# Relative-position attention and low-rank expert feed-forward block with layer norms

A Trainium2 kernel in Tile, and a series of changes to it. Each change is traced through the code, then its result is given.

The kernel handles 16 batches of 1024 rows as 128 query blocks (`u`) of eight key chunks (`c`), one `fill` per step of the main loop. `qkv` normalises a block, projects it and stores q, k (each as a high and a low float16 half) and v in DRAM; `load_q`, `load_k` and `load_v` bring them back into `qa`, `qb`, `qc` and the `k` and `v` tiles. `fill` forms content and relative scores on TensorE and evacuates them into a `T` tile; `rowmax`, `redmax` and `chain` find the row maxima, an accumulating DMA in `shift` subtracts them, and `expo` and `attend` follow at a lag of 12 steps. `qkv`, `load_q` and `post` are generators that `advance()` moves on by one part per step, oldest first. Tile derives the semaphores from the written order of accesses, so a read is ordered after a write only when the write stands earlier in the code.

## The reference

~~~python
import numpy as np
import jax
import jax.numpy as jnp
def _softmax(x, axis=-1):
    return jax.nn.softmax(x, axis=axis)
def _gelu(x):
    return jax.nn.gelu(x, approximate=True)
def _silu(x):
    return jax.nn.silu(x)
def _sigmoid(x):
    return jax.nn.sigmoid(x)
def _layernorm(x, axis=-1, eps=1e-05):
    m = jnp.mean(x, axis=axis, keepdims=True)
    v = jnp.var(x, axis=axis, keepdims=True)
    return (x - m) / jnp.sqrt(v + eps)
def _scatter_add(tgt, idx, src, axis=0):
    return tgt.at[idx].add(src)
def _segment_sum(src, seg, n):
    return jax.ops.segment_sum(src, seg, n)
kernel_name = 'mk_sandwich_d1_jaxref_r4_c14b80'
def setup_inputs(seed: int=0):
    np.random.seed(seed)
    _w = jnp.asarray
    def _L0_attn_setup():
        import jax, jax.numpy as jnp
        import numpy as np
        D_MODEL = 256
        N_HEADS = 16
        HEAD_DIM = D_MODEL // N_HEADS
        MAX_LEN = 512
        BATCH = 2
        SEQ = 512
        key = jax.random.key(seed)
        ks = jax.random.split(key, 10)
        s = 1.0 / np.sqrt(D_MODEL)
        inp = {'x': jax.random.normal(ks[0], (BATCH, SEQ, D_MODEL), dtype=jnp.float32), 'Wq': jax.random.uniform(ks[1], (D_MODEL, D_MODEL), jnp.float32, -s, s), 'bq': jax.random.uniform(ks[2], (D_MODEL,), jnp.float32, -s, s), 'Wk': jax.random.uniform(ks[3], (D_MODEL, D_MODEL), jnp.float32, -s, s), 'bk': jax.random.uniform(ks[4], (D_MODEL,), jnp.float32, -s, s), 'Wv': jax.random.uniform(ks[5], (D_MODEL, D_MODEL), jnp.float32, -s, s), 'bv': jax.random.uniform(ks[6], (D_MODEL,), jnp.float32, -s, s), 'Wo': jax.random.uniform(ks[7], (D_MODEL, D_MODEL), jnp.float32, -s, s), 'bo': jax.random.uniform(ks[8], (D_MODEL,), jnp.float32, -s, s), 'rel_emb': jax.random.normal(ks[9], (MAX_LEN * 2 - 1, HEAD_DIM), dtype=jnp.float32)}
        return inp
    _L0_attn_in = _L0_attn_setup()
    def _L0_ffn_setup():
        import jax, jax.numpy as jnp
        import numpy as np
        B, S, D = (8, 1024, 256)
        E, R, K = (6, 16, 2)
        key = jax.random.key(seed)
        ks = jax.random.split(key, 9)
        sc = 0.02
        return {'x': jax.random.normal(ks[0], (B, S, D), jnp.float32), 'base_W': jax.random.normal(ks[1], (D, D), jnp.float32) * sc, 'base_b': jax.random.normal(ks[2], (D,), jnp.float32) * sc, 'shared_A': jax.random.normal(ks[3], (R, D), jnp.float32) * sc, 'shared_B': jax.random.normal(ks[4], (D, R), jnp.float32) * sc, 'routed_A': jax.random.normal(ks[5], (E, R, D), jnp.float32) * sc, 'routed_B': jax.random.normal(ks[6], (E, D, R), jnp.float32) * sc, 'router_W': jax.random.normal(ks[7], (E, D), jnp.float32) * sc, 'router_b': jax.random.normal(ks[8], (E,), jnp.float32) * sc}
    _L0_ffn_in = _L0_ffn_setup()
    _d = {'L0_attn_x': _L0_attn_in['x'], 'L0_attn_Wq': _L0_attn_in['Wq'], 'L0_attn_bq': _L0_attn_in['bq'], 'L0_attn_Wk': _L0_attn_in['Wk'], 'L0_attn_bk': _L0_attn_in['bk'], 'L0_attn_Wv': _L0_attn_in['Wv'], 'L0_attn_bv': _L0_attn_in['bv'], 'L0_attn_Wo': _L0_attn_in['Wo'], 'L0_attn_bo': _L0_attn_in['bo'], 'L0_attn_rel_emb': _L0_attn_in['rel_emb'], 'L0_ffn_base_W': _L0_ffn_in['base_W'], 'L0_ffn_base_b': _L0_ffn_in['base_b'], 'L0_ffn_shared_A': _L0_ffn_in['shared_A'], 'L0_ffn_shared_B': _L0_ffn_in['shared_B'], 'L0_ffn_routed_A': _L0_ffn_in['routed_A'], 'L0_ffn_routed_B': _L0_ffn_in['routed_B'], 'L0_ffn_router_W': _L0_ffn_in['router_W'], 'L0_ffn_router_b': _L0_ffn_in['router_b']}
    _x0 = _d['L0_attn_x']
    _d['L0_attn_x'] = jax.random.normal(jax.random.fold_in(jax.random.key(seed), 1), (16, 1024, 256), dtype=_x0.dtype)
    del _x0
    return _d
def reference(L0_attn_x, L0_attn_Wq, L0_attn_bq, L0_attn_Wk, L0_attn_bk, L0_attn_Wv, L0_attn_bv, L0_attn_Wo, L0_attn_bo, L0_attn_rel_emb, L0_ffn_base_W, L0_ffn_base_b, L0_ffn_shared_A, L0_ffn_shared_B, L0_ffn_routed_A, L0_ffn_routed_B, L0_ffn_router_W, L0_ffn_router_b):
    def _L0_attn_ref(x, Wq, bq, Wk, bk, Wv, bv, Wo, bo, rel_emb):
        import jax, jax.numpy as jnp
        import numpy as np
        D_MODEL = 256
        N_HEADS = 16
        HEAD_DIM = D_MODEL // N_HEADS
        MAX_LEN = 512
        BATCH = 2
        SEQ = 512
        B, L, _ = x.shape
        def lin(x, W, b):
            return jnp.einsum('bld,ed->ble', x, W) + b
        def split_heads(t):
            return t.reshape(B, L, N_HEADS, HEAD_DIM).transpose(0, 2, 1, 3)
        q = split_heads(lin(x, Wq, bq))
        k = split_heads(lin(x, Wk, bk))
        v = split_heads(lin(x, Wv, bv))
        r = jnp.arange(L)
        idx = r[None, :] - r[:, None] + (MAX_LEN - 1)
        rel = rel_emb[idx]
        qk = jnp.einsum('bhld,bhrd->bhlr', q, k) / np.sqrt(HEAD_DIM)
        qk = qk + jnp.einsum('bhld,lrd->bhlr', q, rel)
        att = jax.nn.softmax(qk, axis=-1)
        out = jnp.einsum('bhlr,bhrd->bhld', att, v)
        out = out.transpose(0, 2, 1, 3).reshape(B, L, D_MODEL)
        return lin(out, Wo, bo)
    def _L0_ffn_ref(x, base_W, base_b, shared_A, shared_B, routed_A, routed_B, router_W, router_b):
        import jax, jax.numpy as jnp
        import numpy as np
        B, S, D = (8, 1024, 256)
        E, R, K = (6, 16, 2)
        base_out = jax.lax.stop_gradient(jnp.einsum('bsi,oi->bso', x, base_W) + base_b)
        shared_out = jnp.einsum('bsr,or->bso', jnp.einsum('bsi,ri->bsr', x, shared_A), shared_B)
        logits = jnp.einsum('bsi,ei->bse', x, router_W) + router_b
        gate = jax.nn.softmax(logits, axis=-1)
        topk_w, topk_i = jax.lax.top_k(gate, K)
        sparse_w = jnp.sum(jax.nn.one_hot(topk_i, E, dtype=gate.dtype) * topk_w[..., None], axis=-2)
        sparse_w = sparse_w / (jnp.sum(sparse_w, axis=-1, keepdims=True) + 1e-06)
        h = jnp.einsum('bsi,eri->bser', x, routed_A)
        routed_outs = jnp.einsum('bser,eor->bseo', h, routed_B)
        routed_out = jnp.einsum('bseo,bse->bso', routed_outs, sparse_w)
        return base_out + shared_out + routed_out
    x = L0_attn_x
    x = x + _layernorm(_L0_attn_ref(_layernorm(x, axis=-1), L0_attn_Wq, L0_attn_bq, L0_attn_Wk, L0_attn_bk, L0_attn_Wv, L0_attn_bv, L0_attn_Wo, L0_attn_bo, L0_attn_rel_emb), axis=-1)
    x = x + _layernorm(_L0_ffn_ref(_layernorm(x, axis=-1), L0_ffn_base_W, L0_ffn_base_b, L0_ffn_shared_A, L0_ffn_shared_B, L0_ffn_routed_A, L0_ffn_routed_B, L0_ffn_router_W, L0_ffn_router_b), axis=-1)
    return x
_drawn_inputs = setup_inputs
def setup_inputs(seed=0):
    import zlib
    import numpy as np
    out = dict(_drawn_inputs(seed))
    spreads = {}
    factors = {}
    for name, (base, spread) in spreads.items():
        noise = np.random.default_rng([zlib.crc32(name.encode()), seed]).standard_normal(out[name].shape)
        drawn = base * np.exp(spread * noise) if base else spread * noise
        out[name] = jnp.asarray(drawn.astype(out[name].dtype))
    for name, factor in factors.items():
        out[name] = (out[name] * factor).astype(out[name].dtype)
    return out
~~~

## The kernel

This version passes the check below.

~~~python
import math
from contextlib import ExitStack
import concourse.bass as bass
import concourse.tile as tile
from concourse import bass_isa, mybir
from concourse.masks import make_identity
from concourse._compat import with_exitstack
F32 = mybir.dt.float32
F16 = mybir.dt.float16
I32 = mybir.dt.int32
AF = mybir.ActivationFunctionType
ALU = mybir.AluOpType
AX = mybir.AxisListType
PSUM = bass.MemoryType.PSUM
DRAM = bass.MemoryType.DRAM
P = 128
L = 1024
D = 256
H = 16
HD = 16
NJ = L // P
NC = L // P
VW = HD + 1
EXP_TOP = 14
XW = 2048
EW = XW + 8
WCAT = 374
TB = 13
LAG = 12
QOFF = 3
DVE_EVAC = (1, 6)
MANUAL = True
EPS = 1e-5
@with_exitstack
def tile_attn_ffn(
    ctx: ExitStack,
    tc: tile.TileContext,
    x: bass.AP,
    wq: bass.AP,
    wk: bass.AP,
    wqT: bass.AP,
    wkT: bass.AP,
    wvT: bass.AP,
    woT: bass.AP,
    bq: bass.AP,
    bk: bass.AP,
    bv: bass.AP,
    bo: bass.AP,
    eT: bass.AP,
    elast: bass.AP,
    wcatT: bass.AP,
    bcat: bass.AP,
    base_b: bass.AP,
    router_b: bass.AP,
    out: bass.AP,
):
    nc = tc.nc
    NB = x.shape[0]
    cst = ctx.enter_context(tc.tile_pool(name="cst", bufs=1))
    dram = ctx.enter_context(tc.tile_pool(name="dram", bufs=1, space=DRAM))
    ident = cst.tile([P, P], F32, tag="ident", name="ident")
    make_identity(nc, ident)
    sc = cst.tile([P, 8], F32, tag="sc", name="sc")
    mhalf = cst.tile([P, 8], F32, tag="mhalf", name="mhalf")
    nc.gpsimd.memset(mhalf[:], -0.5)
    tabA = cst.tile([P, EW], F16, tag="tabA", name="tabA")
    tabB = cst.tile([P, EW], F16, tag="tabB", name="tabB")
    mk = cst.tile([P, 2], F16, tag="mk", name="mk")
    def bcast(ap1, n):
        return bass.AP(ap1.tensor, ap1.offset, [[0, P], [1, n]])
    qs, ks, vs = [], [], []
    for b in range(NB):
        qs.append(dram.tile([2, NJ, D, P], F16, tag=f"qs{b}", name=f"qs{b}"))
        ks.append(dram.tile([2, NC + 3, D, P], F16, tag=f"ks{b}", name=f"ks{b}"))
        vs.append(dram.tile([L, H * VW], F32, tag=f"vs{b}", name=f"vs{b}"))
    wqs = cst.tile([P, 2, D], F32, tag="wqs", name="wqs")
    wks = cst.tile([P, 2, D], F32, tag="wks", name="wks")
    wvs = cst.tile([P, 2, D], F32, tag="wvs", name="wvs")
    wos = cst.tile([P, 2, D], F32, tag="wos", name="wos")
    wcs = cst.tile([P, 2, WCAT], F32, tag="wcs", name="wcs")
    bcs = cst.tile([112, D], F32, tag="bcs", name="bcs")
    bvb = cst.tile([P, D], F32, tag="bvb", name="bvb")
    bob = cst.tile([P, D], F32, tag="bob", name="bob")
    bbb = cst.tile([P, D], F32, tag="bbb", name="bbb")
    rbb = cst.tile([P, 6], F32, tag="rbb", name="rbb")
    bs = cst.tile([P, 6], F32, tag="bs", name="bs")
    es = dram.tile([2, 16, XW], F16, tag="es", name="es")
    gp = [cst.tile([P, 8], F32, tag=f"gp{i}", name=f"gp{i}") for i in range(2)]
    m2 = [cst.tile([P, 8], F32, tag=f"m2{i}", name=f"m2{i}") for i in range(2)]
    for i in range(2):
        nc.vector.memset(gp[i][:], -1.0)
        nc.vector.memset(m2[i][:], -2.0)
    with tc.tile_pool(name="init", bufs=1) as wp:
        wn = wp.tile([P, 4, D], F32, tag="wn", name="wn")
        bqk = wp.tile([P, 6], F32, tag="bqk", name="bqk")
        ef = wp.tile([P, XW // 8], F32, tag="ef", name="ef")
        nc.sync.dma_start(ef[:], eT.rearrange("d (s y) -> (d s) y", s=8))
        nc.sync.dma_start(wqs[:], wqT.rearrange("(c p) e -> p c e", p=P))
        nc.sync.dma_start(wks[:], wkT.rearrange("(c p) e -> p c e", p=P))
        nc.sync.dma_start(wn[:, 0:2, :], wq.rearrange("(c p) d -> p c d", p=P))
        nc.sync.dma_start(wn[:, 2:4, :], wk.rearrange("(c p) d -> p c d", p=P))
        with nc.allow_non_contiguous_dma("small vectors"):
            nc.sync.dma_start(bqk[:, 0:2], bq.rearrange("(c p) -> p c", p=P))
            nc.sync.dma_start(bqk[:, 2:4], bk.rearrange("(c p) -> p c", p=P))
            nc.sync.dma_start(bqk[:, 4:5], elast)
        nc.sync.dma_start(wvs[:], wvT.rearrange("(c p) e -> p c e", p=P))
        nc.sync.dma_start(bvb[:], bcast(bv, D))
        nc.sync.dma_start(wos[:], woT.rearrange("(c p) e -> p c e", p=P))
        nc.sync.dma_start(wcs[:], wcatT.rearrange("(c p) e -> p c e", p=P))
        nc.sync.dma_start(bcs[:], bcat)
        nc.sync.dma_start(bob[:], bcast(bo, D))
        nc.sync.dma_start(bbb[:], bcast(base_b, D))
        nc.sync.dma_start(rbb[:], bcast(router_b, 6))
        bnd = wp.tile([P, 8], F32, tag="bnd", name="bnd")
        nc.vector.tensor_reduce(bnd[:, 0:4], wn[:], AX.X, ALU.add, apply_absolute_value=True)
        ab = wp.tile([P, 4], F32, tag="ab", name="ab")
        nc.vector.tensor_reduce(ab[:], bqk[:, 0:4].unsqueeze(2), AX.X, ALU.add, apply_absolute_value=True)
        nc.vector.scalar_tensor_tensor(bnd[:, 0:4], bnd[:, 0:4], 16.0, ab[:], ALU.mult, ALU.add)
        nc.vector.tensor_reduce(bnd[:, 4:5], ef[:], AX.X, ALU.max, apply_absolute_value=True)
        bm = wp.tile([P, 2], F32, tag="bm", name="bm")
        nc.vector.tensor_tensor(bm[:, 0:1], bnd[:, 0:1], bnd[:, 1:2], ALU.max)
        nc.vector.tensor_tensor(bm[:, 1:2], bnd[:, 2:3], bnd[:, 3:4], ALU.max)
        nc.vector.scalar_tensor_tensor(bm[:, 1:2], bm[:, 1:2], 0.25, bnd[:, 4:5], ALU.mult, ALU.add)
        bx = wp.tile([P, 2], F32, tag="bx", name="bx")
        nc.gpsimd.partition_all_reduce(bx[:], bm[:], P, bass_isa.ReduceOp.max)
        nc.vector.tensor_scalar_max(bx[:], bx[:], 2.0 ** -100)
        bi = wp.tile([P, 2], I32, tag="bi", name="bi")
        nc.vector.tensor_single_scalar(bi[:], bx[:].bitcast(I32), 23, ALU.logical_shift_right)
        si = wp.tile([P, 4], I32, tag="si", name="si")
        nc.vector.tensor_scalar(si[:, 0:2], bi[:], -1, 127 + EXP_TOP + 126, ALU.mult, ALU.add)
        nc.vector.tensor_scalar(si[:, 2:4], bi[:], -(EXP_TOP - 1), None, ALU.add)
        nc.vector.tensor_single_scalar(si[:], si[:], 23, ALU.logical_shift_left)
        sf = si[:].bitcast(F32)
        nc.vector.tensor_copy(sc[:, 0:2], sf[:, 0:2])
        nc.vector.tensor_tensor(sc[:, 2:3], sf[:, 2:3], sf[:, 3:4], ALU.mult)
        nc.vector.tensor_single_scalar(sc[:, 3:4], sc[:, 1:2], 0.25, ALU.mult)
        sq, sk, ds, sk4 = sc[:, 0:1], sc[:, 1:2], sc[:, 2:3], sc[:, 3:4]
        nc.vector.tensor_scalar(ef[:], ef[:], sk, None, ALU.mult)
        eh = wp.tile([P, 2, XW // 8], F16, tag="eh", name="eh")
        nc.vector.tensor_copy(eh[:, 0, :], ef[:])
        nc.vector.tensor_tensor(eh[:, 1, :], ef[:], eh[:, 0, :], ALU.subtract)
        nc.sync.dma_start(es[:].rearrange("t d (s y) -> (d s) t y", s=8), eh[:])
        nc.vector.memset(tabA[:, 0:8], 0.0)
        nc.vector.memset(tabB[:, 0:8], 0.0)
        for tab, rows in ((tabA, ((0, 1), (1, 1), (0, 1), (0, 2), (1, 2), (0, 2), (0, 0), (1, 0))),
                          (tabB, ((0, 3), (1, 3), (0, 3), (0, 7), (1, 7), (0, 7), (0, 0), (0, 4)))):
            for g, (hl, sh) in enumerate(rows):
                nc.sync.dma_start(tab[16 * g:16 * g + 16, sh:sh + XW], es[hl])
        nc.vector.tensor_scalar(wks[:], wks[:], sk4, None, ALU.mult)
        nc.vector.tensor_scalar(wqs[:], wqs[:], sq, None, ALU.mult)
        nc.vector.tensor_scalar(bs[:, 0:2], bqk[:, 0:2], sq, None, ALU.mult)
        nc.vector.tensor_scalar(bs[:, 2:4], bqk[:, 2:4], sk4, None, ALU.mult)
        for i in (4, 5):
            nc.vector.scalar_tensor_tensor(bs[:, i:i + 1], bqk[:, 4:5], sk, bs[:, i - 2:i - 1], ALU.mult, ALU.add)
        mf = wp.tile([P, 4], F32, tag="mf", name="mf")
        for i, (lo_, hi_) in enumerate(((0, 48), (96, 112), (48, 96), (112, 128))):
            nc.vector.tensor_reduce(mf[:, i:i + 1], ident[:, lo_:hi_], AX.X, ALU.add)
        for i in range(2):
            nc.vector.tensor_tensor(mk[:, i:i + 1], mf[:, 2 * i:2 * i + 1], mf[:, 2 * i + 1:2 * i + 2], ALU.add)
    tp = ctx.enter_context(tc.tile_pool(name="tp", bufs=TB))
    kp = ctx.enter_context(tc.tile_pool(name="kp", bufs=8))
    qp = ctx.enter_context(tc.tile_pool(name="qp", bufs=1))
    wp = ctx.enter_context(tc.tile_pool(name="wp", bufs=1))
    psd = ctx.enter_context(tc.tile_pool(name="psd", bufs=2, space=PSUM))
    psa = ctx.enter_context(tc.tile_pool(name="psa", bufs=1, space=PSUM))
    psm = ctx.enter_context(tc.tile_pool(name="psm", bufs=2, space=PSUM))
    psc = ctx.enter_context(tc.tile_pool(name="psc", bufs=1, space=PSUM))
    qc = [qp.tile([96, 2, 8, P], F16, tag=f"qc{i}", name=f"qc{i}") for i in range(2)]
    qa = [qp.tile([P, 32, 3, H], F16, tag=f"qa{i}", name=f"qa{i}") for i in range(2)]
    qb = [qp.tile([P, 16, 4, H], F16, tag=f"qb{i}", name=f"qb{i}") for i in range(2)]
    av = psa.tile([P, 512], F32, tag="av", name="av")
    nc.vector.memset(av[:], 0.0)
    for i in range(2):
        nc.gpsimd.memset(qc[i][:], 0.0)
        nc.gpsimd.memset(qa[i][:], 0.0)
        nc.gpsimd.memset(qb[i][:], 0.0)
    nms = dram.tile([NB * NJ, 2048], F32, tag="nms", name="nms")
    NU = NB * NJ
    def ln_stats(src, tag):
        st = wp.tile([P, 6], F32, tag=tag + "st", name=tag + "st", bufs=2)
        mv = wp.tile([P, 2], F32, tag=tag + "mv", name=tag + "mv", bufs=2)
        rs = wp.tile([P, 1], F32, tag=tag + "rs", name=tag + "rs", bufs=2)
        nc.vector.bn_stats(st[:], src[:])
        nc.vector.bn_aggr(mv[:], st[:])
        nc.gpsimd.tensor_scalar(rs[:], mv[:, 1:2], EPS, None, ALU.add)
        nc.gpsimd.tensor_tensor(rs[:], rs[:], mhalf[:, 0:1], ALU.pow)
        return mv, rs
    def ln_apply(dst, src, st):
        mv, rs = st
        nc.vector.tensor_scalar(dst, src, mv[:, 0:1], rs[:], ALU.subtract, ALU.mult)
    def transposed(src, tag):
        pt = psm.tile([P, 512], F32, tag="pm", name="pt")
        for dc in range(2):
            nc.tensor.transpose(pt[:, dc * P:(dc + 1) * P], src[:, dc * P:(dc + 1) * P], ident[:])
        dst = wp.tile([P, 2, P], F32, tag="w", name=tag, bufs=6)
        nc.scalar.copy(dst[:].rearrange("p c k -> p (c k)"), pt[:, 0:2 * P])
        return dst
    def qkv(u):
        b, j = divmod(u, NJ)
        xt = wp.tile([P, D], F32, tag="xt", name="xt", bufs=2)
        nc.sync.dma_start(xt[:], x[b, j * P:(j + 1) * P, :])
        yield
        st = ln_stats(xt, "a")
        yield
        ht = wp.tile([P, D], F32, tag="w", name="ht", bufs=6)
        ln_apply(ht[:], xt[:], st)
        yield
        hT = transposed(ht, "hT")
        yield
        pm = psm.tile([P, 512], F32, tag="pm", name="pq")
        for i, w in enumerate((wqs, wqs, wks, wks)):
            et = i % 2
            for dc in range(2):
                nc.tensor.matmul(pm[:, i * P:(i + 1) * P], w[:, dc, et * P:(et + 1) * P], hT[:, dc, :],
                                 start=(dc == 0), stop=(dc == 1))
        n = 6 if j >= 5 else 4
        hi = wp.tile([P, 6, P], F16, tag="hi", name="hi")
        lo = wp.tile([P, 6, P], F16, tag="lo", name="lo")
        for i in range(n):
            cols = slice((i - i // 4 * 2) * P, (i - i // 4 * 2 + 1) * P)
            nc.scalar.activation(hi[:, i, :], pm[:, cols], AF.Identity, bias=bs[:, i:i + 1])
            nc.vector.scalar_tensor_tensor(lo[:, i, :], pm[:, cols], bs[:, i:i + 1], hi[:, i, :],
                                           ALU.add, ALU.subtract)
        yield
        for hl, tl in ((0, hi), (1, lo)):
            for i, dst in ((0, qs[b][hl, j]), (2, ks[b][hl, j]), (4, ks[b][hl, j + 3] if j >= 5 else None)):
                if dst is not None:
                    dv = dst.rearrange("(d c h) l -> c h d l", d=HD, c=2)
                    for cc in range(2):
                        nc.sync.dma_start(dv[cc], tl[:, i + cc, :])
        pm = psm.tile([P, 512], F32, tag="pm", name="pv")
        for dc in range(2):
            nc.tensor.matmul(pm[:, 0:D], hT[:, dc, :], wvs[:, dc, :], start=(dc == 0), stop=(dc == 1))
        vt = wp.tile([P, H, VW], F32, tag="vt", name="vt")
        nc.gpsimd.memset(vt[:, :, HD:VW], 1.0)
        nc.vector.tensor_tensor(vt[:, :, 0:HD], pm[:, 0:D].rearrange("p (h d) -> p h d", d=HD),
                                bvb[:].rearrange("p (h d) -> p h d", d=HD), ALU.add)
        yield
        nc.sync.dma_start(vs[b][j * P:(j + 1) * P, :], vt[:].rearrange("p h w -> p (h w)"))
    KT, VT, TT, AC, MQ = {}, {}, {}, {}, {}
    def load_k(b, c, far=False):
        t = kp.tile([96, 8, P], F16, tag="kf" if far else "k", name="k", bufs=2 if far else 8)
        src = ks[b][:, c + 3 * far].rearrange("s (d par h) r -> s par d h r", par=2, d=HD)
        for par in range(2):
            for g, hl in ((0, 0), (1, 1), (2, 0)):
                nc.sync.dma_start(t[48 * par + 16 * g:48 * par + 16 * g + 16, :, :], src[hl, par])
        KT[b, c, far] = t
    def load_v(b, c):
        t = kp.tile([P, H * VW], F32, tag="v", name="v")
        nc.sync.dma_start(t[:], vs[b][c * P:(c + 1) * P, :])
        VT[b, c] = t
    def load_q(u):
        b, j = divmod(u, NJ)
        i = u % 2
        src = qs[b][:, j].rearrange("s (d par h) l -> s par d h l", par=2, d=HD)
        q1 = qp.tile([P, H, P], F16, tag="q1", name="q1")
        for g, hl in enumerate((0, 0, 1, 0, 0, 1, 0, 0)):
            nc.sync.dma_start(q1[16 * g:16 * g + 16, :, :], src[hl].rearrange("par d h l -> d par h l"))
        for par in range(2):
            for g, hl in ((0, 0), (1, 0), (2, 1)):
                rows = slice(48 * par + 16 * g, 48 * par + 16 * g + 16)
                nc.sync.dma_start(qc[i][rows, par, :, :], src[hl, par])
        yield
        m96 = mk[0:96].unsqueeze(1).unsqueeze(3)
        for r in range(2):
            nc.gpsimd.tensor_tensor(
                qa[i][0:96, :, 1 + r, :], q1[0:96].rearrange("p h (x t) -> p t x h", t=4)[:, 1 + r],
                mk[0:96, r:r + 1].unsqueeze(2).to_broadcast([96, 32, H]), ALU.mult)
            yield
        for r in range(2):
            nc.gpsimd.tensor_tensor(
                qb[i][0:96, :, 2 + r, :], q1[0:96].rearrange("p h (x t) -> p t x h", t=8)[:, 3 + 4 * r],
                mk[0:96, r:r + 1].unsqueeze(2).to_broadcast([96, 16, H]), ALU.mult)
        nc.gpsimd.tensor_copy(qa[i][96:P, :, 0, :], q1[96:P].rearrange("p h (x t) -> p t x h", t=4)[:, 0])
        yield
        for g in (6, 7):
            nc.sync.dma_start(q1[16 * g:16 * g + 16, :, :], src[1].rearrange("par d h l -> d par h l"))
        yield
        for r in range(2):
            nc.gpsimd.tensor_tensor(
                qb[i][96:P, :, r, :], q1[96:P].rearrange("p h (x t) -> p t x h", t=8)[:, 4 * r],
                mk[96:P, r:r + 1].unsqueeze(2).to_broadcast([32, 16, H]), ALU.mult)
    def fill(u, c):
        b, j = divmod(u, NJ)
        i = u % 2
        T = tp.tile([P, H, P], F32, tag="T", name="T")
        far = c - j >= 5
        k = KT[b, c, far]
        for hb in range(2):
            ps = psd.tile([P, 2, 512], F32, tag="ps", name="ps")
            for qq in range(2):
                l32 = 2 * hb + qq
                bank = ps[:, qq, :]
                bl = bank.rearrange("p (l h) -> p l h", h=H)
                for g in range(0 if far else 4):
                    G = 4 * l32 + g
                    x0 = P * c - P * j - 8 * G + 1023
                    for a in range(2):
                        nc.tensor.matmul(bl[:, 8 * g + 4 * a:8 * g + 4 * a + 3], tabA[:, x0 - 4 * a:x0 - 4 * a + P],
                                         qa[i][:, 2 * G + a], start=(g == 0 and a == 0), stop=False,
                                         skip_group_check=True)
                    o = bl[:, 8 * g:8 * g + 8]
                    o = bass.AP(o.tensor, o.offset, [o.ap[0], [3 * H, 2], [4 * H, 2], [1, H]])
                    nc.tensor.matmul(o, tabB[:, x0:x0 + P], qb[i][:, G], start=False, stop=False,
                                     skip_group_check=True)
                bv_ = bank.rearrange("p (l a hp) -> p hp a l", l=32, a=2)
                for hp in range(8):
                    nc.tensor.matmul(bv_[:, hp], k[:, hp, :], qc[i][:, :, hp, 32 * l32:32 * l32 + 32],
                                     start=(far and hp == 0), stop=(hp == 7), skip_group_check=True)
            dstv = T[:, :, 64 * hb:64 * hb + 64].rearrange("p h l -> p l h")
            srcv = ps[:].rearrange("p q (l h) -> p (q l) h", h=H)
            if hb == 1 and c in DVE_EVAC:
                nc.vector.tensor_copy(dstv, srcv)
            else:
                nc.scalar.copy(dstv, srcv)
        TT[u, c] = T
    def rowmax(u, c):
        tf = TT[u, c][:].rearrange("p h l -> p (h l)")
        if c == 1:
            AC[u] = wp.tile([P, 2048], F32, tag="acc", name="acc")
            nc.vector.tensor_tensor(AC[u][:], TT[u, 0][:].rearrange("p h l -> p (h l)"), tf, ALU.max)
        elif 1 < c < NC - 1:
            nc.vector.tensor_tensor(AC[u][:], AC[u][:], tf, ALU.max)
    def redmax(u, last):
        mq = wp.tile([P, 64], F32, tag=f"mq{last}", name="mq")
        src = TT[u, NC - 1][:].rearrange("p h l -> p (h l)") if last else AC.pop(u)[:]
        nc.vector.tensor_reduce(mq[:], src.rearrange("p (b k) -> p b k", k=32), AX.X, ALU.max,
                                apply_transpose=True)
        MQ[u, last] = mq
        if last:
            nc.vector.tensor_tensor(mq[:], mq[:], MQ.pop((u, 0))[:], ALU.max)
    def chain(u):
        mq = MQ.pop((u, 1))
        pm = psm.tile([P, 512], F32, tag="pm", name="pm")
        nc.tensor.transpose(pm[0:64, 0:P], mq[:], ident[:])
        nm = wp.tile([64, 32], F32, tag="nm", name="nm")
        nc.vector.tensor_reduce(nm[:], pm[0:64, 0:P].rearrange("p (a j) -> p j a", j=32), AX.X, ALU.max,
                                negate=True)
        row = nms[u, :]
        nc.sync.dma_start(row.rearrange("(b j) -> b j", j=32), nm[:])
    def shift(u, c):
        row = nms[u, :]
        src = bass.AP(row.tensor, row.offset, [[0, P], [1, 2048]])
        nc.gpsimd.dma_start(TT[u, c][:].rearrange("p h l -> p (h l)"), src, accum_op=ALU.add)
    def expo(u, c):
        tf = TT[u, c][:].rearrange("p h l -> p (h l)")
        nc.scalar.activation(tf, tf, AF.Exp, scale=ds)
    def attend(u, c):
        T = TT.pop((u, c))
        v = VT[u // NJ, c]
        for s in range(4):
            for jj in range(4):
                h = 4 * s + jj
                hh = 8 * (h % 2) + h // 2
                nc.tensor.matmul(av[32 * jj:32 * jj + VW, s * P:(s + 1) * P], v[:, h * VW:(h + 1) * VW],
                                 T[:, hh, :], start=(c == 0 and s == 0), stop=(c == NC - 1 and s == 3),
                                 skip_group_check=True)
    def post(u):
        b, j = divmod(u, NJ)
        avs = wp.tile([P, 512], F32, tag="avs", name="avs")
        nc.vector.tensor_copy(avs[:], av[:])
        yield
        pm = psm.tile([P, 512], F32, tag="pm", name="pf")
        for s in range(4):
            nc.tensor.transpose(pm[:, s * P:(s + 1) * P], avs[:, s * P:(s + 1) * P], ident[:])
        pv = pm[:].rearrange("p (h w) -> p h w", w=32)
        rc = wp.tile([P, H], F32, tag="rc", name="rc")
        nc.vector.reciprocal(rc[:], pv[:, :, HD])
        ot = wp.tile([P, D], F32, tag="w", name="ot", bufs=6)
        nc.vector.tensor_tensor(ot[:].rearrange("p (h d) -> p h d", d=HD), pv[:, :, 0:HD],
                                rc[:].unsqueeze(2).to_broadcast([P, H, HD]), ALU.mult)
        yield
        oT = transposed(ot, "oT")
        xo = wp.tile([P, D], F32, tag="w", name="xo", bufs=6)
        nc.sync.dma_start(xo[:], x[b, j * P:(j + 1) * P, :])
        yield
        pm = psm.tile([P, 512], F32, tag="pm", name="po")
        for dc in range(2):
            nc.tensor.matmul(pm[:, 0:D], oT[:, dc, :], wos[:, dc, :], start=(dc == 0), stop=(dc == 1))
        y = wp.tile([P, D], F32, tag="w", name="y", bufs=6)
        nc.vector.tensor_tensor(y[:], pm[:, 0:D], bob[:], ALU.add)
        st = ln_stats(y, "b")
        yield
        ln_apply(y[:], y[:], st)
        x1 = wp.tile([P, D], F32, tag="x1", name="x1", bufs=2)
        nc.gpsimd.tensor_tensor(x1[:], xo[:], y[:], ALU.add)
        yield
        st = ln_stats(x1, "c")
        yield
        h2 = wp.tile([P, D], F32, tag="w", name="h2", bufs=6)
        ln_apply(h2[:], x1[:], st)
        yield
        gT = transposed(h2, "gT")
        yield
        pc = psc.tile([P, 512], F32, tag="pc", name="pc")
        for dc in range(2):
            nc.tensor.matmul(pc[:, 0:WCAT], gT[:, dc, :], wcs[:, dc, :], start=(dc == 0), stop=False,
                             skip_group_check=True)
        g = gp[u % 2]
        sm = wp.tile([P, 32], F32, tag="sm", name="sm")
        lg, ge, nmx, ssum = sm[:, 0:6], sm[:, 8:14], sm[:, 14:15], sm[:, 15:16]
        nc.vector.tensor_tensor(lg, pc[:, D + 112:WCAT], rbb[:], ALU.add)
        nc.vector.tensor_reduce(nmx, lg, AX.X, ALU.max, negate=True)
        nc.scalar.activation(ge, lg, AF.Exp, bias=nmx, accum_out=ssum)
        yield
        nc.vector.reciprocal(ssum, ssum)
        nc.vector.tensor_scalar(g[:, 0:6], ge, ssum, None, ALU.mult)
        m8, rp, w6 = sm[:, 16:24], sm[:, 24:32], sm[:, 0:6]
        nc.vector.max(m8, g[:])
        nc.vector.tensor_copy(m2[u % 2][:, 0:2], m8[:, 0:2])
        nc.vector.match_replace(rp, m2[u % 2][:], g[:], 0.0)
        nc.vector.tensor_tensor(w6, g[:, 0:6], rp[:, 0:6], ALU.subtract)
        nc.vector.tensor_reduce(ssum, w6, AX.X, ALU.add)
        nc.vector.tensor_scalar(ssum, ssum, 1e-6, None, ALU.add)
        nc.vector.reciprocal(ssum, ssum)
        hs = wp.tile([P, 7, 16], F32, tag="hs", name="hs")
        nc.scalar.copy(hs[:, 0, :], pc[:, D:D + 16])
        nc.vector.scalar_tensor_tensor(hs[:, 1:7, :], pc[:, D + 16:D + 112].rearrange("p (e r) -> p e r", r=16),
                                       ssum, w6.unsqueeze(2).to_broadcast([P, 6, 16]), ALU.mult, ALU.mult)
        yield
        pt = psm.tile([P, 512], F32, tag="pm", name="ph")
        nc.tensor.transpose(pt[0:112, 0:P], hs[:].rearrange("p e r -> p (e r)"), ident[:])
        hsT = wp.tile([112, P], F32, tag="hsT", name="hsT")
        nc.scalar.copy(hsT[:], pt[0:112, 0:P])
        yield
        nc.tensor.matmul(pc[:, 0:D], hsT[:], bcs[:], start=False, stop=True, skip_group_check=True)
        y2 = wp.tile([P, D], F32, tag="w", name="y2", bufs=6)
        nc.vector.tensor_tensor(y2[:], pc[:, 0:D], bbb[:], ALU.add)
        st = ln_stats(y2, "d")
        yield
        ln_apply(y2[:], y2[:], st)
        nc.gpsimd.tensor_tensor(y2[:], x1[:], y2[:], ALU.add)
        yield
        nc.sync.dma_start(out[b, j * P:(j + 1) * P, :], y2[:])
    NS = NU * NC
    live = []
    def advance():
        for g in list(live):
            if next(g, live) is live:
                live.remove(g)
    def drive(g):
        live.append(g)
    with tc.manual_schedule() if MANUAL else ExitStack():
        for t in range(NJ + 1):
            if t < NJ:
                drive(qkv(t))
            advance()
            if t == 6:
                for _ in load_q(0):
                    pass
            if t >= 6:
                load_k(0, t - 6)
        for s in range(NS + LAG + 2 * NC + 12):
            if LAG <= s < NS + LAG:
                expo(*divmod(s - LAG, NC))
            if s >= LAG + NC and (s - LAG) % NC == 0 and (s - LAG) // NC <= NU:
                g = post((s - LAG) // NC - 1)
                next(g)
                drive(g)
            if 1 <= s <= NS:
                u, c = divmod(s - 1, NC)
                rowmax(u, c)
                if c == NC - 2:
                    pass
                if c == NC - 1:
                    redmax(u, 1)
            if s < NS:
                u, c = divmod(s, NC)
                fill(u, c)
                if c == NC - 1:
                    redmax(u, 0)
            if s >= NC and s % NC == 0 and s // NC <= NU:
                chain(s // NC - 1)
            advance()
            if LAG <= s < NS + LAG:
                attend(*divmod(s - LAG, NC))
            if s < NS:
                b, j = divmod(u, NJ)
                if c == 1 and u + 1 < NU:
                    drive(load_q(u + 1))
                if c == QOFF and u + NJ < NU:
                    drive(qkv(u + NJ))
                if b == 0 and j == 0 and c + 3 < NC:
                    load_k(0, c + 3)
                s1 = s + 4
                u1, c1 = divmod(s1, NC)
                if u1 < NU and c1 - u1 % NJ >= 5:
                    load_k(u1 // NJ, c1, True)
                if s >= 3:
                    u1, c1 = divmod(s - 3, NC)
                    if u1 % NJ == NJ - 1 and u1 + 1 < NU:
                        load_k(u1 // NJ + 1, c1)
            elif s == NS:
                pass
            if s >= LAG - 4:
                u2, c2 = divmod(s - LAG + 4, NC)
                if u2 < NU and u2 % NJ == 0:
                    load_v(u2 // NJ, c2)
            if NC + 1 <= s < NS + NC + 1:
                shift(*divmod(s - NC - 1, NC))
def layout(**i):
    import numpy as np
    a = {k: np.asarray(v) for k, v in i.items()}
    g = lambda n: a["L0_attn_" + n]
    f = lambda n: a["L0_ffn_" + n]
    r = g("rel_emb")
    ext = np.concatenate([r[511:1023], r, np.repeat(r[1022:1023], 513, axis=0)], axis=0)
    pe = np.arange(256).reshape(8, 2, 16).transpose(1, 0, 2).reshape(256)
    ra = f("routed_A").reshape(96, 256)
    rb = f("routed_B").transpose(0, 2, 1).reshape(96, 256)
    d = dict(
        x=g("x"), wq=g("Wq")[pe], wk=g("Wk")[pe], wqT=g("Wq").T[:, pe], wkT=g("Wk").T[:, pe], wvT=g("Wv").T, woT=g("Wo").T,
        bq=g("bq")[pe], bk=g("bk")[pe], bv=g("bv"), bo=g("bo"),
        eT=ext.T, elast=np.tile(r[1022], 8).reshape(128, 1),
        wcatT=np.concatenate([f("base_W"), f("shared_A"), ra, f("router_W")], axis=0).T,
        bcat=np.concatenate([f("shared_B").T, rb], axis=0),
        base_b=f("base_b"), router_b=f("router_b"),
    )
    return {k: np.ascontiguousarray(v) for k, v in d.items()}
def kernel(**inputs):
    import concourse.bacc as _bacc
    from concourse.bass_utils import run_bass_kernel_spmd as _run
    nc = _bacc.Bacc("TRN2", target_bir_lowering=False, num_devices=1)
    arrays, args = {}, []
    for name, a in layout(**inputs).items():
        arrays[f"in_{name}_dram"] = a
        args.append(nc.dram_tensor(f"in_{name}_dram", a.shape, mybir.dt.from_np(a.dtype), kind="ExternalInput").ap())
    shape = arrays["in_x_dram"].shape
    args.append(nc.dram_tensor("out_0_dram", shape, F32, kind="ExternalOutput").ap())
    with tile.TileContext(nc, schedule_with_timeline_sim=True) as tc:
        tile_attn_ffn(tc, *args)
    r = _run(nc, [arrays], core_ids=[0])
    return r.results[0]["out_0_dram"]
~~~

## The check

Each version is built for the chip and then run in the instruction-level simulator with its race detector on. The run must end, and the outputs must be finite and agree with the reference within bounds. A version can fail by a data race (a PSUM bank conflict among them), a semaphore race, a deadlock, NaN or inf, wrong values, a read of memory that it has not written, or a refusal by the build. The simulator fills memory that was never written with NaN and refuses most reads of bytes that still belong to an earlier tile. Tile gives a tile its slot at its first write; tiles of one tag take their slots in the order in which the code first writes them, while other ready work may be reordered; a deadlock over slots is found when the kernel is built.

## Change 1, to the kernel above

~~~diff
--- before.py
+++ after.py
@@ -486,8 +486,8 @@
                 u1, c1 = divmod(s1, NC)
                 if u1 < NU and c1 - u1 % NJ >= 5:
                     load_k(u1 // NJ, c1, True)
-                if s >= 3:
-                    u1, c1 = divmod(s - 3, NC)
+                if s >= 1:
+                    u1, c1 = divmod(s - 1, NC)
                     if u1 % NJ == NJ - 1 and u1 + 1 < NU:
                         load_k(u1 // NJ + 1, c1)
             elif s == NS:
~~~

The change issues `load_k` for the next batch one step after the `fill` of the same chunk in the last query block, instead of three steps after it. Two things are to be checked: whether `qkv` has written every chunk of `ks` before `load_k` reads it, and whether each `k` slot has had its last read by `fill` when the new tile takes it.

`qkv(u + NJ)` is driven at `c == QOFF`, after that step's `advance()`, so its first part runs one step later, and its `ks` DMAs stand in the sixth part. For `qkv(15)` the drive is at step 59, the six parts run at steps 60 to 65, and `ks[1][hl, 7]` is written at step 65. `load_k(1, c1)` now comes at step 57 + c1. Chunk 6 is read at step 63 and was written by `qkv(14)` at step 57. Chunk 7 is read at step 64, when `advance()` has run only the fifth part of `qkv(15)`, the `hi` and `lo` arithmetic. Its DMAs stand in the code before any write of those rows, so Tile can only order the write after them.

The tag `k` has eight slots. `fill(7, c)` at step 56 + c is the last reader of `KT[0, c, False]`, and the new tile's first write comes at step 57 + c, so the slots hold. What `load_k(1, 7)` fetches is DRAM that nothing has written, which the simulator fills with NaN.

Verdict: it produces NaN or inf.

Result: the version produced NaN or inf.

~~~text
NonfiniteError: ks1_75 has 16384 nan elements, 100%
~~~

## Change 2, to the kernel above

~~~diff
--- before.py
+++ after.py
@@ -28,6 +28,7 @@
 TB = 13
 LAG = 12
 QOFF = 3
+QW = 2
 DVE_EVAC = (1, 6)
 MANUAL = True
 EPS = 1e-5
@@ -142,8 +143,8 @@
         nc.sync.dma_start(es[:].rearrange("t d (s y) -> (d s) t y", s=8), eh[:])
         nc.vector.memset(tabA[:, 0:8], 0.0)
         nc.vector.memset(tabB[:, 0:8], 0.0)
-        for tab, rows in ((tabA, ((0, 1), (1, 1), (0, 1), (0, 2), (1, 2), (0, 2), (0, 0), (1, 0))),
-                          (tabB, ((0, 3), (1, 3), (0, 3), (0, 7), (1, 7), (0, 7), (0, 0), (0, 4)))):
+        for tab, rows in ((tabA, ((0, 1), (1, 1), (0, 1), (0, 2), (0, 2), (1, 2), (0, 0), (1, 0))),
+                          (tabB, ((0, 3), (1, 3), (0, 3), (0, 7), (0, 7), (1, 7), (0, 0), (0, 4)))):
             for g, (hl, sh) in enumerate(rows):
                 nc.sync.dma_start(tab[16 * g:16 * g + 16, sh:sh + XW], es[hl])
         nc.vector.tensor_scalar(wks[:], wks[:], sk4, None, ALU.mult)
@@ -197,8 +198,9 @@
         return dst
     def qkv(u):
         b, j = divmod(u, NJ)
-        xt = wp.tile([P, D], F32, tag="xt", name="xt", bufs=2)
+        xt = wp.tile([P, D], F32, tag="xt", name="xt", bufs=3)
         nc.sync.dma_start(xt[:], x[b, j * P:(j + 1) * P, :])
+        yield
         yield
         st = ln_stats(xt, "a")
         yield
@@ -219,6 +221,8 @@
         for i in range(n):
             cols = slice((i - i // 4 * 2) * P, (i - i // 4 * 2 + 1) * P)
             nc.scalar.activation(hi[:, i, :], pm[:, cols], AF.Identity, bias=bs[:, i:i + 1])
+        for i in range(n):
+            cols = slice((i - i // 4 * 2) * P, (i - i // 4 * 2 + 1) * P)
             nc.vector.scalar_tensor_tensor(lo[:, i, :], pm[:, cols], bs[:, i:i + 1], hi[:, i, :],
                                            ALU.add, ALU.subtract)
         yield
@@ -242,8 +246,8 @@
         t = kp.tile([96, 8, P], F16, tag="kf" if far else "k", name="k", bufs=2 if far else 8)
         src = ks[b][:, c + 3 * far].rearrange("s (d par h) r -> s par d h r", par=2, d=HD)
         for par in range(2):
-            for g, hl in ((0, 0), (1, 1), (2, 0)):
-                nc.sync.dma_start(t[48 * par + 16 * g:48 * par + 16 * g + 16, :, :], src[hl, par])
+            nc.sync.dma_start(t[32 * par:32 * par + 32], src[:, par])
+        nc.sync.dma_start(t[64:96], src[0])
         KT[b, c, far] = t
     def load_v(b, c):
         t = kp.tile([P, H * VW], F32, tag="v", name="v")
@@ -254,27 +258,32 @@
         i = u % 2
         src = qs[b][:, j].rearrange("s (d par h) l -> s par d h l", par=2, d=HD)
         q1 = qp.tile([P, H, P], F16, tag="q1", name="q1")
-        for g, hl in enumerate((0, 0, 1, 0, 0, 1, 0, 0)):
-            nc.sync.dma_start(q1[16 * g:16 * g + 16, :, :], src[hl].rearrange("par d h l -> d par h l"))
+        qrow = qs[b][:, j].rearrange("s (d f) l -> s d (f l)", d=HD)
+        def rep(hl, n):
+            return bass.AP(qrow.tensor, qrow[hl].offset, [[0, n]] + list(qrow[hl].ap))
+        q1f = q1[:].rearrange("p h l -> p (h l)")
+        nc.sync.dma_start(q1f[0:32], rep(0, 2))
+        nc.sync.dma_start(q1f[32:64], rep(1, 2))
+        nc.sync.dma_start(q1f[64:128], rep(0, 4))
         for par in range(2):
-            for g, hl in ((0, 0), (1, 0), (2, 1)):
-                rows = slice(48 * par + 16 * g, 48 * par + 16 * g + 16)
-                nc.sync.dma_start(qc[i][rows, par, :, :], src[hl, par])
-        yield
-        m96 = mk[0:96].unsqueeze(1).unsqueeze(3)
+            sp = src[0, par]
+            nc.sync.dma_start(qc[i][32 * par:32 * par + 32, par, :, :],
+                              bass.AP(sp.tensor, sp.offset, [[0, 2]] + list(sp.ap)))
+            nc.sync.dma_start(qc[i][64 + 16 * par:80 + 16 * par, par, :, :], src[1, par])
+        for _ in range(QW):
+            yield
         for r in range(2):
             nc.gpsimd.tensor_tensor(
                 qa[i][0:96, :, 1 + r, :], q1[0:96].rearrange("p h (x t) -> p t x h", t=4)[:, 1 + r],
                 mk[0:96, r:r + 1].unsqueeze(2).to_broadcast([96, 32, H]), ALU.mult)
-            yield
+        yield
         for r in range(2):
             nc.gpsimd.tensor_tensor(
                 qb[i][0:96, :, 2 + r, :], q1[0:96].rearrange("p h (x t) -> p t x h", t=8)[:, 3 + 4 * r],
                 mk[0:96, r:r + 1].unsqueeze(2).to_broadcast([96, 16, H]), ALU.mult)
         nc.gpsimd.tensor_copy(qa[i][96:P, :, 0, :], q1[96:P].rearrange("p h (x t) -> p t x h", t=4)[:, 0])
         yield
-        for g in (6, 7):
-            nc.sync.dma_start(q1[16 * g:16 * g + 16, :, :], src[1].rearrange("par d h l -> d par h l"))
+        nc.sync.dma_start(q1f[96:128], rep(1, 2))
         yield
         for r in range(2):
             nc.gpsimd.tensor_tensor(
@@ -441,15 +450,15 @@
     def drive(g):
         live.append(g)
     with tc.manual_schedule() if MANUAL else ExitStack():
-        for t in range(NJ + 1):
+        for t in range(NJ + 2):
             if t < NJ:
                 drive(qkv(t))
             advance()
-            if t == 6:
+            if t == 7:
                 for _ in load_q(0):
                     pass
-            if t >= 6:
-                load_k(0, t - 6)
+            if t >= 7:
+                load_k(0, t - 7)
         for s in range(NS + LAG + 2 * NC + 12):
             if LAG <= s < NS + LAG:
                 expo(*divmod(s - LAG, NC))
@@ -461,22 +470,20 @@
                 u, c = divmod(s - 1, NC)
                 rowmax(u, c)
                 if c == NC - 2:
-                    pass
+                    redmax(u, 0)
                 if c == NC - 1:
                     redmax(u, 1)
             if s < NS:
                 u, c = divmod(s, NC)
                 fill(u, c)
-                if c == NC - 1:
-                    redmax(u, 0)
-            if s >= NC and s % NC == 0 and s // NC <= NU:
-                chain(s // NC - 1)
             advance()
             if LAG <= s < NS + LAG:
                 attend(*divmod(s - LAG, NC))
+            if s >= NC and s % NC == 0 and s // NC <= NU:
+                chain(s // NC - 1)
             if s < NS:
                 b, j = divmod(u, NJ)
-                if c == 1 and u + 1 < NU:
+                if c == 0 and u + 1 < NU:
                     drive(load_q(u + 1))
                 if c == QOFF and u + NJ < NU:
                     drive(qkv(u + NJ))
@@ -486,8 +493,8 @@
                 u1, c1 = divmod(s1, NC)
                 if u1 < NU and c1 - u1 % NJ >= 5:
                     load_k(u1 // NJ, c1, True)
-                if s >= 3:
-                    u1, c1 = divmod(s - 3, NC)
+                if s >= 4:
+                    u1, c1 = divmod(s - 4, NC)
                     if u1 % NJ == NJ - 1 and u1 + 1 < NU:
                         load_k(u1 // NJ + 1, c1)
             elif s == NS:
~~~

The change regroups the `tabA` and `tabB` rows, loads the `q1`, `qc` and `k` rows with fewer DMAs, and moves several steps of `qkv`, `load_q`, `load_k`, `redmax` and `chain`. Two things are to be checked: whether each row group multiplies the intended high and low halves under the `mk` masks, and whether every `ks`, `qa`, `qb` and `qc` write precedes the `load_k` or `fill` that reads it.

The `q1` groups now hold high, high, low, low, high, high, high, high. Rows 0–47 meet `tabA` high, low, high; rows 48–95 meet high, high, low. Either mask thus selects high·high, high·low and low·high, and `tabB` matches. Groups 6 and 7 get their low half from `rep(1, 2)`. `k` keeps parity 0 in rows 0–31 and 64–79 and parity 1 in the rest; `qc` puts high, high, low in the same rows, and its other rows stay zero.

`qkv` now writes `ks` in its seventh part. Chunk 7 of the next batch is written at step 64b + 66 and read at 64b + 67; in the prologue chunk j is written at t = j + 6 and read at j + 7. Batch 0's last far chunk is written in `advance()` of step 3, ahead of its `load_k`. `load_q(u + 1)` spans steps 8u + 1 to 8u + 6, between `fill(u - 1, 7)` at 8u − 1 and `fill(u + 1, 0)` at 8u + 8. The third `xt` slot covers the extra yield: `ln_apply` of `qkv(t - 3)` precedes the DMA of `qkv(t)`. `redmax(u, 0)` still follows `rowmax(u, 6)`, and `chain(u)` at step 8u + 8 still precedes `shift(u, 0)` at 8u + 9.

Verdict: it passes the check.

Result: the version passed the check.

## Change 3, to the kernel above

~~~diff
--- before.py
+++ after.py
@@ -219,6 +219,8 @@
         for i in range(n):
             cols = slice((i - i // 4 * 2) * P, (i - i // 4 * 2 + 1) * P)
             nc.scalar.activation(hi[:, i, :], pm[:, cols], AF.Identity, bias=bs[:, i:i + 1])
+        for i in range(n):
+            cols = slice((i - i // 4 * 2) * P, (i - i // 4 * 2 + 1) * P)
             nc.vector.scalar_tensor_tensor(lo[:, i, :], pm[:, cols], bs[:, i:i + 1], hi[:, i, :],
                                            ALU.add, ALU.subtract)
         yield
@@ -260,8 +262,8 @@
             for g, hl in ((0, 0), (1, 0), (2, 1)):
                 rows = slice(48 * par + 16 * g, 48 * par + 16 * g + 16)
                 nc.sync.dma_start(qc[i][rows, par, :, :], src[hl, par])
-        yield
-        m96 = mk[0:96].unsqueeze(1).unsqueeze(3)
+        for _ in range(3):
+            yield
         for r in range(2):
             nc.gpsimd.tensor_tensor(
                 qa[i][0:96, :, 1 + r, :], q1[0:96].rearrange("p h (x t) -> p t x h", t=4)[:, 1 + r],
@@ -275,6 +277,7 @@
         yield
         for g in (6, 7):
             nc.sync.dma_start(q1[16 * g:16 * g + 16, :, :], src[1].rearrange("par d h l -> d par h l"))
+        yield
         yield
         for r in range(2):
             nc.gpsimd.tensor_tensor(
@@ -476,7 +479,7 @@
                 attend(*divmod(s - LAG, NC))
             if s < NS:
                 b, j = divmod(u, NJ)
-                if c == 1 and u + 1 < NU:
+                if c == 0 and u + 1 < NU:
                     drive(load_q(u + 1))
                 if c == QOFF and u + NJ < NU:
                     drive(qkv(u + NJ))
~~~

The change splits the `hi` and `lo` loops in `qkv`, starts `load_q` for the next block one step earlier, and adds three yields inside `load_q`. Two things are to be checked: whether the last part of `load_q` writes `qb[i][96:P]` before the first `fill` of that block reads it, and whether `pm` and `hi` stay valid until the separate loop has computed `lo`.

`load_q(u + 1)` is driven at step 8u. Its `qa` products fall at steps 8u + 4 and 8u + 5, `qb[i][0:96]` and the `tensor_copy` at 8u + 6, the low-half DMAs at 8u + 7, and `qb[i][96:P]` at 8u + 9. `fill(u + 1, 0)` and `fill(u + 1, 1)` run at 8u + 8 and 8u + 9, ahead of `advance()`, so both read rows 96:P of block u − 1, or the `memset` zeros. These rows carry only `lo`, at most 2^-11 of q, for query rows 0 and 4 of each eight; the high products in `qa` are ready. Sixteen products |q|·|`rel_emb`| sum to about 6, so a logit moves by at most about 2·6/2048 = 0.006 on a quarter of the keys, inside the bounds. The bytes are written, and Tile orders the later write after the reads. `load_q(u + 2)` takes the single `q1` slot at 8u + 9 too, but `advance()` runs the older `load_q(u + 1)` first.

Each `lo[:, i, :]` reads `pm[:, cols]` and `hi[:, i, :]`. Tile releases a tile only after all its accessors, so neither the `pm` slot nor the single `hi` slot is reused before the second loop has read it.

Verdict: it passes the check.

Result: the version passed the check.

## Change 4, on top of change 2

~~~diff
--- before.py
+++ after.py
@@ -198,7 +198,7 @@
         return dst
     def qkv(u):
         b, j = divmod(u, NJ)
-        xt = wp.tile([P, D], F32, tag="xt", name="xt", bufs=3)
+        xt = wp.tile([P, D], F32, tag="xt", name="xt", bufs=2)
         nc.sync.dma_start(xt[:], x[b, j * P:(j + 1) * P, :])
         yield
         yield
~~~

The change reduces the `xt` tag in `qkv` from three slots to two, leaving its yields as they are. Two things are to be checked: whether in the prologue a third `xt` can get its slot without blocking the `ln_apply` that releases the first, and whether the DMA into a reused slot waits for both `ln_stats` and `ln_apply` of the earlier tile.

`xt` is filled in the first part of `qkv` and last read by `ln_apply` in the fourth; each prologue step with `t < NJ` starts one `qkv`, and `advance()` runs older ones first. At t = 5 the sync queue reaches the DMA into the `xt` of `qkv(5)`. Both slots are held, by `qkv(3)` and `qkv(4)`, and `ln_apply` of `qkv(3)` is written at t = 6. As "DMA: Bandwidth & Descriptors" in the Trainium skill says, the issuing sequencer does the waiting, so the DMAs behind it on sync wait too under `manual_schedule`.

Those at t = 6 include the DMAs that read `hi` of `qkv(0)`. `hi` has one slot, so ScalarE cannot write `hi` of `qkv(1)`. VectorE then stops at `lo` of `qkv(1)`, and `ln_apply` of `qkv(3)` stands later in that FIFO queue. It would release the `xt` slot that sync waits for: the circle is closed.

A slot's release depends on all accessors, `ln_stats` and `ln_apply` included, so reuse would be ordered correctly; here that release is never reached.

Verdict: it deadlocks.

Result: the version deadlocked.

~~~text
DeadlockException: Deadlock detected!
Tile xt_334 (needed by I-335, InstDMACopy from kernel.py::202) is waiting for a slot of tag 'xt' (without tag= or offset=, a tile's tag is its name) of pool 'wp' (bufs=2); all of that tag's slots are held by xt_283, xt_299.
Tile hi_359 (needed by I-361, InstActivation from kernel.py::223) is waiting for a slot of tag 'hi' (without tag= or offset=, a tile's tag is its name) of pool 'wp' (bufs=1); all of that tag's slots are held by hi_310.
Tile pv_394 (needed by I-395, InstMatmult from kernel.py::237) is waiting for a slot of tag 'pm' of pool 'psm' (bufs=2); all of that tag's slots are held by pq_350, pt_369.
If the tiles on a line above must be live at the same time, raise bufs= for their tag or give some of them another tag.
[cut]
~~~

## Change 5, on top of change 2

~~~diff
--- before.py
+++ after.py
@@ -312,7 +312,7 @@
                     o = bass.AP(o.tensor, o.offset, [o.ap[0], [3 * H, 2], [4 * H, 2], [1, H]])
                     nc.tensor.matmul(o, tabB[:, x0:x0 + P], qb[i][:, G], start=False, stop=False,
                                      skip_group_check=True)
-                bv_ = bank.rearrange("p (l a hp) -> p hp a l", l=32, a=2)
+                bv_ = bank.rearrange("p (l hp a) -> p hp a l", l=32, a=2)
                 for hp in range(8):
                     nc.tensor.matmul(bv_[:, hp], k[:, hp, :], qc[i][:, :, hp, 32 * l32:32 * l32 + 32],
                                      start=(far and hp == 0), stop=(hp == 7), skip_group_check=True)
@@ -360,9 +360,8 @@
         for s in range(4):
             for jj in range(4):
                 h = 4 * s + jj
-                hh = 8 * (h % 2) + h // 2
                 nc.tensor.matmul(av[32 * jj:32 * jj + VW, s * P:(s + 1) * P], v[:, h * VW:(h + 1) * VW],
-                                 T[:, hh, :], start=(c == 0 and s == 0), stop=(c == NC - 1 and s == 3),
+                                 T[:, h, :], start=(c == 0 and s == 0), stop=(c == NC - 1 and s == 3),
                                  skip_group_check=True)
     def post(u):
         b, j = divmod(u, NJ)
@@ -387,7 +386,7 @@
         for dc in range(2):
             nc.tensor.matmul(pm[:, 0:D], oT[:, dc, :], wos[:, dc, :], start=(dc == 0), stop=(dc == 1))
         y = wp.tile([P, D], F32, tag="w", name="y", bufs=6)
-        nc.vector.tensor_tensor(y[:], pm[:, 0:D], bob[:], ALU.add)
+        nc.vector.tensor_tensor(y[:], pm[:, 0:D], bob, ALU.add)
         st = ln_stats(y, "b")
         yield
         ln_apply(y[:], y[:], st)
~~~

The change interleaves the two head parities in the `bv_` view, indexes `T` by `h` in `attend`, and passes `bob` unsliced in `post`. Two things are to be checked: whether the matmuls from `qa` and `qb` put each head in the same column of `ps` as those through `bv_`, and whether `T[:, h, :]` holds the head whose columns of `v` it multiplies.

`layout` permutes the weights by `pe`, so the projected rows run by parity, then pair, and true head 2·hp + par sits at index 8·par + hp. `load_q` keeps that order in the 16 columns of `q1`, and the products into `qa` and `qb` keep it too, so the matmuls with `tabA` and `tabB` add the relative term of head 2·hp + par to column 8·par + hp of `bl`. The new view `"p (l hp a) -> p hp a l"` sends the content term of that head to column 2·hp + a. The two agree only where 8a + hp = 2hp + a, which is column 0 and column 15. Column 5, for example, receives the content of head 5 and the relative term of head 10.

`attend` reads `T[:, h, :]` with the columns of `v` for head h. The content part of that column is head h, but the relative part belongs to another head in 14 of 16 columns. `bob` without a slice names the same `[P, D]` tile and alters no bytes. Softmax weights in those 14 heads come from mixed logits, so the output is wrong.

Verdict: it gives wrong values.

Result: the version gave wrong values.

~~~text
output 0 (16, 1024, 256): relative error 8.097e-01 (under 2e-2 is asked for); farthest at (6, 352, 174): 3.5222861766815186 for -4.554605484008789
~~~

## Change 6, to the kernel above

~~~diff
--- before.py
+++ after.py
@@ -446,10 +446,9 @@
                 drive(qkv(t))
             advance()
             if t == 6:
-                for _ in load_q(0):
-                    pass
-            if t >= 6:
-                load_k(0, t - 6)
+                drive(load_q(0))
+            if t >= 7:
+                load_k(0, t - 7)
         for s in range(NS + LAG + 2 * NC + 12):
             if LAG <= s < NS + LAG:
                 expo(*divmod(s - LAG, NC))
@@ -480,8 +479,8 @@
                     drive(load_q(u + 1))
                 if c == QOFF and u + NJ < NU:
                     drive(qkv(u + NJ))
-                if b == 0 and j == 0 and c + 3 < NC:
-                    load_k(0, c + 3)
+                if b == 0 and j == 0 and c + 2 < NC:
+                    load_k(0, c + 2)
                 s1 = s + 4
                 u1, c1 = divmod(s1, NC)
                 if u1 < NU and c1 - u1 % NJ >= 5:
~~~

The change drives `load_q(0)` through `advance` instead of running it to its end at once, and issues the first batch's `load_k` calls one step later. Two things are to be checked: whether `qa[0]`, `qb[0]` and `qc[0]` are completely written before `fill(0, 0)` reads them, and whether each `KT[0, c, False]` is set and loaded before the first `fill` that uses it.

`drive(load_q(0))` at t = 6 puts the first part into `advance()` at t = 7 and the second at t = 8, where the prologue ends; the other four run at steps 0 to 3. In a step `fill` stands ahead of `advance()`. `qc[0]` is complete at t = 7, but at `fill(0, 0)` only index 1 of `qa[0]` has been written. Index 2 follows at step 0, `qb[0][0:96]` and the copy into `qa[0][96:P, :, 0]` at step 1; until then these are zeros from `memset`. Against keys 0–127, query rows l = 0, 2 and 3 mod 4 therefore lose their relative term, and `fill(0, 1)` loses it for l = 0 and 3 mod 4. With unit-variance `rel_emb` and no division by 4, that term is larger than the content term.

Chunks 0 and 1 are loaded at t = 7 and 8, chunk c + 2 at step c, two steps before its `fill` index. `qkv(j)` writes chunk j at t = j + 5, and step 0 follows t = 8, so `KT` holds. Rows 0–127 of batch 0, except those with l = 1 mod 4, get wrong softmax weights.

Verdict: it gives wrong values.

Result: the version gave wrong values.

~~~text
output 0 (16, 1024, 256): relative error 3.089e-02 (under 2e-2 is asked for); farthest at (0, 88, 63): 3.840953826904297 for -0.8922898769378662
~~~

## Change 7, to the kernel above

~~~diff
--- before.py
+++ after.py
@@ -480,8 +480,8 @@
                     drive(load_q(u + 1))
                 if c == QOFF and u + NJ < NU:
                     drive(qkv(u + NJ))
-                if b == 0 and j == 0 and c + 3 < NC:
-                    load_k(0, c + 3)
+                if b == 0 and j == 0 and c + 2 < NC:
+                    load_k(0, c + 2)
                 s1 = s + 4
                 u1, c1 = divmod(s1, NC)
                 if u1 < NU and c1 - u1 % NJ >= 5:
~~~

The change makes the main loop's `load_k` during the first query block request chunk `c + 2` instead of `c + 3`, with the prologue's loads unchanged. Two things are to be checked: whether every first write of a `k` tile in the first batch finds one of the eight slots free, and whether each `KT[0, c, False]` that `fill` reads is loaded from `ks` in time.

The prologue calls `load_k(0, t - 6)` at t = 6, 7 and 8, for chunks 0, 1 and 2. The main loop now loads chunks 2 to 7 at steps 0 to 5, so chunk 2 has two tiles and batch 0 has nine tiles on eight slots. `KT[0, 2, False]` is rebound at step 0, before `fill(0, 2)` at step 2, so the first chunk-2 tile has only its six DMA writes as accessors. Its release depends on those alone, and its slot returns to the free pool for the ninth tile, chunk 7 at step 5. Batch 1 loads chunk c at step 59 + c, after the last read by `fill(7, c)` at 56 + c.

`qkv(j)` writes `ks` in its sixth part, at t = j + 5, and step 0 follows t = 8. Prologue loads read chunk j at t = j + 6; the main loop reads chunk j at step j − 2, two steps later than the write. `fill(0, j)` for j = 2, 3, 4 comes at step j, after its load. Chunks 5 to 7 of block 0 use the `kf` tiles, and their `k` tiles are first read from step 13 on.

Verdict: it passes the check.

Result: the version passed the check.
